# A change to a kernel

A Trainium2 kernel in raw Bass. Each change is traced through the code before it is run; then its result is given, and at the end why.

## The inputs

From the reference program:

~~~python
kernel_name = 'mk_macaron_d2_jaxref_r8_f5cf4f'
~~~

The reference program's inputs, by name, type and shape:

~~~text
L0_attn_x: float32 [16, 256, 128]
L0_attn_Wqa: float32 [128, 64]
L0_attn_Wqb: float32 [64, 128]
L0_attn_Wkva: float32 [128, 32]
L0_attn_Wkvb: float32 [32, 64]
L0_attn_Wout: float32 [128, 128]
L0_attn_bout: float32 [128]
L0_ffn_w_gate: float32 [352, 128]
L0_ffn_w_up: float32 [352, 128]
L0_ffn_w_down: float32 [128, 352]
L1_attn_Wqkv: float32 [128, 384]
L1_attn_bqkv: float32 [384]
L1_attn_Wout: float32 [128, 128]
L1_attn_bout: float32 [128]
L1_ffn_router_w: float32 [8, 128]
L1_ffn_w_gate: float32 [8, 128, 512]
L1_ffn_w_up: float32 [8, 128, 512]
L1_ffn_w_down: float32 [8, 512, 128]
~~~

## The kernel

This version passes the check below. Parts that the changes do not touch are left out, as marked.

~~~python
from contextlib import ExitStack
import numpy as np
import concourse.bass as bass
from concourse import mybir
F32 = mybir.dt.float32
BF16 = mybir.dt.bfloat16
I32 = mybir.dt.int32
ALU = mybir.AluOpType
ACT = mybir.ActivationFunctionType
AX = mybir.AxisListType
P = 128
D = 128
B, S = 16, 256
NT = B * S // P
EPS = 1e-5
I0 = 352
BLK = 16
NBX, NBH = D // BLK, I0 // BLK
HC = [(0, 128), (128, 128), (256, 96)]
EXPO, HALF = 0x7F800000, 0x00400000
BINADE, BASE = 2.0 ** 23 / 12, 2.0 ** 23 * 2 / 3
MAGIC = 1.5 * 2.0 ** 22
NUDGE = 1.0 - 2.0 ** -22
H, DH = 16, 8
SL = 64
QL, KVL = 64, 32
NEG = -1e30
NE, FF = 8, 512
FC = FF // P
GT = 4
NG = NT // GT
RING = 4
NS = 72
UN = 24
TABLES = P + 2 * P + 3 * 384
NL = NS + RING
assert NS % UN == 0 and UN % RING == 0 and NS >= (2 * NT * P + NE * (P - 1)) // P
CR = 2
ROUND = 1.5 * 2.0 ** 23
def ds(start, n):
    return slice(start, start + n) if isinstance(start, int) else bass.ds(start, n)
class Chain:
    def __init__(self, eng, sem):
        self.eng, self.sem, self.base, self.n = eng, sem, 0, 0
    def did(self, ins):
        ins.then_inc(self.sem, 1)
        self.n += 1
    def settle(self):
        self.wait_ge(self.sem, self.base + self.n)
    def wait_ge(self, sem, value):
        self.eng.wait_ge(sem, value)
    def run(self, ins):
        self.did(ins)
        self.settle()
    def enter(self, i, per_pass):
        self.start = self.base + self.n
        self.base, self.n, self.per_pass = self.start + i * per_pass, 0, per_pass
    def leave(self, passes):
        assert self.n == self.per_pass, (self.n, self.per_pass)
        self.base, self.n = self.start + passes * self.per_pass, 0
def quantise(nc, ch, src, t, cols, free=None, read=None):
    c = slice(*cols)
    b = slice(cols[0] // BLK, cols[1] // BLK)
# ... lines 64 to 66 left out
    v = nc.vector
    ch.run(v.tensor_reduce(amax, blocks, AX.X, ALU.max, apply_absolute_value=True))
    if free:
        ch.wait_ge(*free)
    ch.run(v.tensor_scalar(scale, amax, 1.0 / 6.0, 1e-12, ALU.mult, ALU.max))
    ch.run(v.reciprocal(inv, scale))
    ch.run(v.tensor_scalar(inv, inv, NUDGE * 2.0 ** 22, None, ALU.mult))
    last = v.tensor_tensor(xn.rearrange("p (n k) -> p n k", k=BLK), blocks,
                           inv.unsqueeze(2).broadcast_to([P, nb, BLK]), ALU.mult)
# ... lines 76 to 78 left out
    else:
        ch.run(last)
    ch.run(v.tensor_scalar(mg.bitcast(I32), xn.bitcast(I32), 0x7FFFFFFF, None, ALU.bitwise_and))
    ch.run(v.tensor_scalar(mg, mg, MAGIC, None, ALU.max))
    return v.scalar_tensor_tensor(xn, xn, 2.0 ** -22, mg, ALU.mult, ALU.add)
def split_bias(v, ch, k):
    ch.did(v.memset(k.bias[:, :], 0.0))
    ch.run(v.tensor_copy(k.bpart[:, :], k.bload[:, :]))
    ch.did(v.tensor_copy(k.bias[0:1, :], k.bpart[0:1, :]))
    ch.run(v.tensor_tensor(k.bload[:, :], k.bload[:, :], k.bpart[:, :], ALU.subtract))
    ch.run(v.tensor_copy(k.bpart[:, :], k.bload[:, :]))
    ch.did(v.tensor_copy(k.bias[32:33, :], k.bpart[32:33, :]))
    ch.run(v.tensor_tensor(k.bload[:, :], k.bload[:, :], k.bpart[:, :], ALU.subtract))
    return v.tensor_copy(k.bias[64:65, :], k.bload[64:65, :])
QD = 6
def dequantise(nc, out, t, cols, minus, done):
    c = slice(*cols)
    b = slice(cols[0] // BLK, cols[1] // BLK)
    nb = (cols[1] - cols[0]) // BLK
    q = t["mg"][:, c]
    nc.gpsimd.tensor_tensor(q, t["xn"][:, c], t["mg"][:, c], ALU.subtract).then_inc(minus[0], 1)
    nc.gpsimd.wait_ge(*minus)
    nc.gpsimd.tensor_tensor(out[:, c].rearrange("p (n k) -> p n k", k=BLK), q.rearrange("p (n k) -> p n k", k=BLK),
                            t["scale"][:, b].unsqueeze(2).broadcast_to([P, nb, BLK]), ALU.mult).then_inc(done, 1)
class Stats:
    def __init__(self, k):
        self.k = k
        self.var = k.sem("variances_ready")
        self.std = k.sem("square_roots_ready")
        self.ready = k.sem("statistics_ready")
# ... lines 109 to 125 left out
    def scalar(self, eng, phase):
        k = self.k
        eng.wait_ge(self.var, phase + 1)
        k.nc.scalar.activation(k.std[:, :], k.veps[:, :], ACT.Sqrt).then_inc(self.std, 1)
def bn_stats(k, tile):
    return k.nc.vector.bn_stats(k.bn[:, ds(tile, 1), :], k.X[:, ds(tile, 1), :])
def normalise(k, tile, out):
    return k.nc.vector.tensor_scalar(out, k.X[:, ds(tile, 1), :], k.mean[:, ds(tile, 1)],
                                     k.rstd[:, ds(tile, 1)], ALU.subtract, ALU.mult)
class Ffn:
    N = NT // 2
    STEPS, FIRST = N + 5, 4
    HID = 2 * D
    def __init__(self, k, run):
        self.k, self.run = k, run
        self.x0 = run * self.N
        self.q0 = run * (self.N + 2)
        self.s_xn = k.sem("ffn_xn")
        self.s_xn_read = k.sem("ffn_xn_read")
        self.s_sq = k.sem("ffn_squares")
        self.s_rounded = k.sem("ffn_rounded")
        self.s_xq = k.sem("ffn_xq")
        self.s_hq = k.sem("ffn_hq")
        self.s_xqT_ps = k.sem("ffn_xqT_ps")
        self.s_xqT = k.sem("ffn_xqT")
        self.s_gu_ps = k.sem("ffn_gu_ps")
        self.s_silu = k.sem("ffn_silu")
        self.s_h = k.sem("ffn_h")
        self.s_hqT_ps = k.sem("ffn_hqT_ps")
        self.s_hqT = k.sem("ffn_hqT")
        self.s_y_ps = k.sem("ffn_y_ps")
        self.s_added = k.sem("ffn_added")
    def has(self, i):
        return not isinstance(i, int) or 0 <= i < self.N
    def later(self, i, n=1):
        return self.run or not isinstance(i, int) or i >= n
    def walk(self, eng, fn, ch=None, per=0):
        for z in range(self.FIRST):
            fn(z, z % 2)
# ... lines 165 to 174 left out
    def vector(self, eng, ch):
        k, v = self.k, self.k.nc.vector
        x0, q0, HID = self.x0, self.q0, self.HID
        def quantised(z, p):
# ... lines 179 to 187 left out
            if h:
                eng.wait_ge(self.s_h, x0 + z - 1)
            ch.run(v.tensor_reduce(amax, blocks, AX.X, ALU.max, apply_absolute_value=True))
            if x and self.later(z, 2):
# ... lines 192 to 200 left out
        def fn(z, p):
# ... lines 202 to 211 left out
            if self.has(z - 1):
                eng.wait_ge(self.s_silu, x0 + z)
                v.tensor_tensor(k.fxh[1 - p][:, HID:k.FW].rearrange("p (a b) -> p a b", a=2), k.sg[:, :, :],
                                k.PS[:, 2:4, 0:I0], ALU.mult).then_inc(self.s_h, 1)
        self.walk(eng, fn, ch, 5)
    def add(self, eng, i):
        k, v = self.k, self.k.nc.vector
        eng.wait_ge(self.s_y_ps, self.x0 + i + 1)
        v.scalar_tensor_tensor(k.X[:, ds(2 * i, 2), :], k.PS[:, 7, 0:256].rearrange("p (a b) -> p a b", a=2),
                               0.5, k.X[:, ds(2 * i, 2), :], ALU.mult, ALU.add).then_inc(self.s_added, 1)
        eng.wait_ge(self.s_added, self.x0 + i + 1)
        for j in range(2):
            bn_stats(k, 2 * i + j)
# ... lines 225 to 227 left out
        def dequantised(c, p):
            b = slice(c.start // BLK, c.stop // BLK)
            mg = k.fmg[p][:, c]
            return g.tensor_tensor(k.xhq[:, c].rearrange("p (n k) -> p n k", k=BLK), mg.rearrange("p (n k) -> p n k", k=BLK),
                                   k.fscale[:, p, b].unsqueeze(2).broadcast_to([P, b.stop - b.start, BLK]), ALU.mult)
        def fn(z, p):
            x, h = self.has(z), self.has(z - 2)
            if x or h:
                eng.wait_ge(self.s_rounded, q0 + z + 1)
            if x:
                if self.later(z):
                    eng.wait_ge(self.s_xqT_ps, x0 + z)
                dequantised(slice(0, HID), p).then_inc(self.s_xq, 1)
            if h:
                if self.later(z - 2):
                    eng.wait_ge(self.s_hqT_ps, x0 + z - 2)
                dequantised(slice(HID, k.FW), p).then_inc(self.s_hq, 1)
        self.walk(eng, fn)
    def tensor(self, eng):
        k, t = self.k, self.k.nc.tensor
        x0, HID = self.x0, self.HID
        def fn(z, p):
# ... lines 250 to 266 left out
            if x:
                eng.wait_ge(self.s_xqT, x0 + z + 1)
                if self.later(z):
                    eng.wait_ge(self.s_h, x0 + z)
                for j in range(2):
                    for w, bank in ((0, 0), (1, 2)):
# ... lines 273 to 285 left out
    def scalar(self, eng):
        k, s = self.k, self.k.nc.scalar
        x0, q0, HID = self.x0, self.q0, self.HID
        def normalised(i, p):
            for j in range(2):
                ins = s.activation(k.fxh[p][:, j * D:(j + 1) * D], k.X[:, ds(2 * i + j, 1), :].squeeze(1), ACT.Identity,
                                   bias=k.nmr[:, ds(2 * i + j, 1)], scale=k.rstd[:, ds(2 * i + j, 1)])
            ins.then_inc(self.s_xn, 1)
        eng.wait_ge(self.k.sem("statistics_ready"), self.phase + 1)
        normalised(0, 0)
        normalised(1, 1)
        def squared(z, p):
            if self.has(z) or self.has(z - 2):
                c = slice(0 if self.has(z) else HID, k.FW if self.has(z - 2) else HID)
                eng.wait_ge(self.s_xn_read, q0 + z + 1)
                if self.has(z) and self.later(z, 2):
                    eng.wait_ge(self.s_xq, x0 + z - 1)
                if self.has(z - 4) or (self.has(z - 2) and self.run):
                    eng.wait_ge(self.s_hq, x0 + z - 3)
                s.activation(k.fmg[p][:, c], k.fxn[p][:, c], ACT.Square, scale=BINADE ** 0.5).then_inc(self.s_sq, 1)
        squared(0, 0)
        def fn(z, p):
            if self.has(z):
                eng.wait_ge(self.s_xqT_ps, x0 + z + 1)
                if self.later(z):
                    eng.wait_ge(self.s_gu_ps, x0 + z)
                s.activation(k.xqT[:, :], k.PS[:, 4, 0:256], ACT.Copy).then_inc(self.s_xqT, 1)
                if not isinstance(z, int) or z + 2 < self.N:
                    eng.wait_ge(self.s_xn_read, q0 + z + 1)
                    normalised(z + 2, p)
            squared(z + 1, 1 - p)
            if self.has(z):
                eng.wait_ge(self.s_gu_ps, x0 + z + 1)
                if self.later(z):
                    eng.wait_ge(self.s_h, x0 + z)
                s.activation(k.sg[:, :, :], k.PS[:, 0:2, 0:I0], ACT.Silu).then_inc(self.s_silu, 1)
            if self.has(z - 2):
                eng.wait_ge(self.s_hqT_ps, x0 + z - 1)
                if self.later(z - 2):
                    eng.wait_ge(self.s_y_ps, x0 + z - 2)
                s.activation(k.hqT[:, :, 0:2, :].rearrange("p a b c -> p a (b c)"), k.PS[:, 5:7, 0:256], ACT.Copy)
                s.activation(k.hqT[0:96, :, 2, :], k.PS[0:96, 5:7, 256:384], ACT.Copy).then_inc(self.s_hqT, 1)
        self.walk(eng, fn)
class Attention:
    def __init__(self, k, run, low_rank):
        self.k, self.low, self.run = k, low_rank, run
        self.b0 = run * B
        name = "attn"
        self.ORDER = self.LOW_ORDER if low_rank else self.FULL_ORDER
        self.KH = 8 if low_rank else H
        self.KP = self.KH * SL // P
        self.GV = 4 if low_rank else H
        self.W = D + (self.KH + self.GV) * DH
        self.NK0 = P if low_rank else S
        self.scale = DH ** -0.5 if low_rank else float(np.float32(1.0 / np.sqrt(D)))
        self.s_xn = k.sem(name + "_xn")
        self.s_xnT_ps = k.sem(name + "_xnT_ps")
        self.s_xnT = k.sem(name + "_xnT")
        self.s_low_ps = k.sem(name + "_low_ps")
        self.s_low = k.sem(name + "_low")
        self.s_proj_ps = k.sem(name + "_proj_ps")
        self.s_r = k.sem(name + "_r")
        self.s_v = k.sem(name + "_v")
        self.s_rope = k.sem(name + "_rope")
        self.s_split_q = k.sem(name + "_split_q")
        self.s_split_k = k.sem(name + "_split_k")
        self.s_kT = k.sem(f"attn_kT{run}")
        self.s_qT = k.sem(f"attn_qT{run}")
        self.s_go = k.sem("attn_go")
        self.s_nat_ps = k.sem(name + "_nat_ps")
        self.s_nat_read = k.sem(name + "_nat_read")
        self.s_m = k.sem(name + "_m")
        self.s_mT_ps = k.sem(name + "_mT_ps")
        self.s_mrow = k.sem(name + "_mrow")
        self.s_mput = k.sem(f"attn_mput{run}")
        self.s_s_ps = k.sem(name + "_s_ps")
        self.s_p = k.sem(name + "_p")
        self.s_pv = k.sem(name + "_pv")
        self.s_kept = k.sem(name + "_kept")
        self.s_seen = k.sem(name + "_seen")
        self.s_heads = k.sem(name + "_heads")
        self.s_back_ps = k.sem(name + "_back_ps")
        self.s_o = k.sem(name + "_o")
        self.s_oT_ps = k.sem(name + "_oT_ps")
        self.s_oT = k.sem(name + "_oT")
        self.s_y_ps = k.sem(name + "_y_ps")
        self.s_added = k.sem(name + "_added")
        self.s_pool = k.sem(name + "_pool")
        self.before, self.bank, self.cleared = None, 2, None
    LOW_ORDER = [(2, "split", 1), (5, "s", 7), (3, "nat", 2), (5, "pv", 2), (3, "nat", 3), (3, "nat", 4),
# ... lines 376 to 380 left out
    FULL_ORDER = [(5, "back"), (5, "norm"), (4, "s", 2), (3, "nat", 6), (3, "nat", 7), (4, "s", 3), (5, "oT"),
# ... lines 382 to 386 left out
    BUFFERED = ("xT", "proj", "s", "nat", "back")
    SMALL = ("low", "mT", "oT", "y")
    STEPS, FIRST, PASSES = B + 5, 7, 3
    def read(self, name, a, b):
        return {"s": (self.s_p, 8 * b + a + 1), "nat": (self.s_nat_read, 8 * b + a + 1),
                "back": (self.s_o, b + 1), "xT": (self.s_xnT, b + 1),
                "proj": (self.s_r, b + 1), "low": (self.s_low, b + 1), "mT": (self.s_mrow, b + 1),
                "oT": (self.s_oT, b + 1), "y": (self.s_added, b + 1)}[name]
    def users(self, t, names):
        for stage, name, *arg in self.ORDER:
            if name in names and (name != "low" or self.low):
                if not isinstance(t, int) or 0 <= t - stage - self.b0 < B:
                    yield name, arg[0] if arg else 0, t - stage
    def walk(self, eng, fn, ch=None, per=0):
        turn = 0
        def step(t, phase):
# ... lines 403 to 434 left out
    def later(b, n=1):
        return not isinstance(b, int) or b >= n
    def nat_cols(self):
        return [(S, P), (0, S)] if self.low else [(0, S), (S, S)]
    def s_cols(self):
        return [(P, 0, S), (0, P, P)] if self.low else [(0, 0, S), (S, 0, S)]
    def masks(self, transposed):
        k, two = self.k, lambda x: x.rearrange("p (b c) -> p b c", b=2)
        if not self.low:
            return [(lambda b: b[:, P:P + 192], k.band[:, 0:192]), (lambda b: b[:, 192:384], k.band[:, 192:384])]
        if transposed:
            return [(lambda b: two(b[:, 0:2 * P])[:, :, 0:64], two(k.causal_s[:, 0:P])),
                    (lambda b: b[:, 0:2 * P], k.causal_s[:, P:3 * P])]
        return [(lambda b: b[:, P:3 * P], k.causal_n[:, 0:2 * P]),
                (lambda b: two(b[:, P:3 * P])[:, :, 64:P], two(k.causal_n[:, 2 * P:3 * P]))]
    def masked(self, t, transposed):
        k = self.k
        for e, (cols, table) in enumerate(self.masks(transposed)):
            for u in range(2):
                rows = slice(SL * u, SL * u + SL)
                last = t.matmul(cols(k.PS[:, self.bank + u, :]), k.eye2[rows, e, :], table[rows], start=False,
                                stop=e == 1, skip_group_check=True)
        return last
    def tensor(self, eng):
        k, t = self.k, self.k.nc.tensor
        KP = self.KP
        eng.wait_ge(self.s_pool, self.run + 1)
        def fn(name, a, b, p):
            if self.before:
                eng.wait_ge(*self.before)
            if self.cleared:
                eng.wait_ge(*self.cleared)
# ... lines 467 to 471 left out
            elif name == "low" and self.low:
                eng.wait_ge(self.s_xnT, b + 1)
                t.matmul(k.PS[0:QL + KVL, 1, 0:S], k.wa[:, :], k.xnT[:, :], start=True,
                         stop=True).then_inc(self.s_low_ps, 1)
            elif name == "proj":
                if self.low:
# ... lines 478 to 558 left out
    def scalar(self, eng):
        k, s = self.k, self.k.nc.scalar
        def fn(name, a, b, p):
            if name == "xT":
                eng.wait_ge(self.s_xnT_ps, b + 1)
                if self.later(b):
                    eng.wait_ge(self.s_low_ps if self.low else self.s_proj_ps, b)
                s.activation(k.xnT[:, :], k.PS[:, self.bank, 0:S], ACT.Copy).then_inc(self.s_xnT, 1)
            elif name == "low" and self.low:
                eng.wait_ge(self.s_low_ps, b + 1)
                if self.later(b):
                    eng.wait_ge(self.s_proj_ps, b)
                s.activation(k.low[:, :], k.PS[0:QL + KVL, 1, 0:S], ACT.Copy).then_inc(self.s_low, 1)
            elif name == "proj":
                eng.wait_ge(self.s_proj_ps, b + 1)
                if self.later(b):
                    eng.wait_ge(self.s_split_q, b)
                    eng.wait_ge(self.s_split_k, b)
                    eng.wait_ge(self.s_v, b)
                s.activation(k.r0[:, :, 0:self.W], k.PS[:, self.bank:self.bank + 2, 0:self.W],
                             ACT.Copy).then_inc(self.s_r, 1)
            elif name == "mT":
                eng.wait_ge(self.s_mT_ps, b + 1)
                if self.later(b, self.b0 + 1):
                    eng.wait_ge(self.s_mput, 64 * (b - self.b0))
                s.activation(k.mrow[:, :], k.PS[0:32, 1, 0:P].bitcast(BF16), ACT.Copy).then_inc(self.s_mrow, 1)
            elif name == "s":
                eng.wait_ge(self.s_s_ps, 8 * b + a + 1)
                if a % 2 == 0 and (a >= 4 or self.later(b)):
                    eng.wait_ge(self.s_pv, 4 * b + a // 2 - 1)
                w = S + self.NK0
                s.activation(k.pt[:, a % 4, :, 0:w], k.PS[:, self.bank:self.bank + 2, 0:w], ACT.Exp,
                             scale=self.scale).then_inc(self.s_p, 1)
            elif name == "evac":
                eng.wait_ge(self.s_pv, 4 * b + 2 * a + 2)
                if a == 0 and self.later(b):
                    eng.wait_ge(self.s_back_ps, b)
                s.activation(k.heads[:, 2 * a:2 * a + 2, :], k.PS[:, 0, :].rearrange("p (g t) -> p g t", g=2),
                             ACT.Copy).then_inc(self.s_heads, 1)
            elif name == "oT":
                eng.wait_ge(self.s_oT_ps, b + 1)
                if self.later(b):
                    eng.wait_ge(self.s_y_ps, b)
                s.activation(k.oT[:, :], k.PS[:, 1, 0:S], ACT.Copy).then_inc(self.s_oT, 1)
        self.walk(eng, fn)
# ... lines 604 to 689 left out
    def gpsimd(self, eng, ch):
        k, g = self.k, self.k.nc.gpsimd
        KH, GV = self.KH, self.GV
# ... lines 693 to 696 left out
        def copy(out, x):
            return g.tensor_tensor(out, x, k.gone[:, :].unsqueeze(2).unsqueeze(3).broadcast_to(list(x.shape)), ALU.mult)
# ... lines 699 to 704 left out
        def fn(name, a, b, p):
            if name == "split" and a == 0:
# ... lines 707 to 719 left out
                g.tensor_tensor(ks[:, :, :, 1, :], dk, ks[:, :, :, 0, :], ALU.subtract).then_inc(self.s_split_k, 1)
            elif name == "stk" and a == 0:
                eng.wait_ge(self.s_r, b + 1)
                if self.later(b, 3):
                    eng.wait_ge(self.s_pv, 4 * (b - 2))
                copy(k.v[p][:, :, 0:GV, 0:DH], rv).then_inc(self.s_v, 1)
            elif name == "s" and not self.low:
                eng.wait_ge(self.s_p, 8 * b + a + 1)
                eng.sem_inc(self.s_seen, 1)
# ... lines 729 to 754 left out
class Moe:
    def __init__(self, k, name, run, last):
        self.k, self.run, self.last = k, run, last
        self.s_xn = k.sem(name + "_xn")
        self.s_xnT_ps = k.sem(name + "_xnT_ps")
        self.s_xnT = k.sem(name + "_xnT")
        self.s_lg_ps = k.sem(name + "_lg_ps")
        self.s_lg = k.sem(name + "_lg")
        self.s_e = k.sem(name + "_e")
        self.s_mask = k.sem(name + "_mask")
        self.s_rank_ps = k.sem(name + "_rank_ps")
        self.s_hot = k.sem(name + "_hot")
        self.s_list_ps = k.sem(name + "_list_ps")
        self.s_eq = k.sem(name + "_eq")
        self.s_part = k.sem(name + "_part")
        self.s_eid = k.sem(name + "_eid")
        self.s_list = k.sem(name + "_list")
        self.s_xT_ps = k.sem(name + "_xT_ps")
        self.s_xT = k.sem(name + "_xT")
        self.s_gate_ps = k.sem(name + "_gate_ps")
        self.s_silu = k.sem(name + "_silu")
        self.s_up_ps = k.sem(name + "_up_ps")
        self.s_h = k.sem(name + "_h")
        self.s_wst = k.sem(name + "_wst")
        self.s_y_ps = k.sem(name + "_y_ps")
        self.s_y = k.sem(name + "_y")
        self.s_half = k.sem(name + "_half")
        self.s_added = k.sem(name + "_added")
        self.s_stored = k.sem(name + "_stored")
        self.s_scaled = k.sem(name + "_scaled")
        self.ld0, self.st0 = run * 16 * (NS // RING + 1), run * 16 * (NS // RING)
        self.ga0 = run * 16 * (NG // RING)
        self.s_ld = [k.sem(f"moe_loaded_{i}") for i in range(RING)]
        self.s_st = [k.sem(f"moe_stored_{i}") for i in range(RING)]
        self.s_ga = [k.sem(f"moe_gathered_{i}") for i in range(RING)]
    def tensor(self, eng):
        k, t = self.k, self.k.nc.tensor
        def transposes(g):
            eng.wait_ge(self.s_xn, g + 1)
            if g >= 4:
                eng.wait_ge(self.s_xnT, g - 3)
            for j in range(GT):
                last = t.transpose(k.PS[:, g % 4, j * P:(j + 1) * P], k.xng[g][:, j, :], k.ident[:, :])
            last.then_inc(self.s_xnT_ps, 1)
        def logits(g):
            eng.wait_ge(self.s_xnT, g + 1)
            for j in range(GT):
                o = (g * GT + j) * NE
                last = t.matmul(k.PS[:, 4, o:o + NE], k.xnTg[g % 4][:, j * P:(j + 1) * P], k.rw[:, :],
                                start=True, stop=True)
            last.then_inc(self.s_lg_ps, 1)
        transposes(0)
# ... lines 807 to 811 left out
        eng.wait_ge(self.s_mask, 1)
        t.matmul(k.PS[:, 5, 0:NT * NE], k.before[:, :], k.chosen[:, :], start=True, stop=True)
        t.matmul(k.PS[:, 6, 0:NT * NE], k.onesb[:, :], k.chosen[:, :], start=True, stop=True).then_inc(self.s_rank_ps, 1)
        for g in range(NG):
            eng.wait_ge(self.s_hot, g + 1)
            eng.wait_ge(self.s_part, g + 1)
            for i in range(2 * GT):
                last = t.matmul(k.PS[:, 7, 0:2 * NL], k.hotb[:, g % 2, i, :], k.hota[:, g % 2, i, :],
                                start=g + i == 0, stop=g == NG - 1 and i == 2 * GT - 1, skip_group_check=True)
            last.then_inc(self.s_list_ps, 1)
        eng.sem_inc(self.s_y_ps, CR)
        eng.wait_ge(self.s_eid, 1)
        def expert(n):
            return t.value_load(k.eid[0:1, ds(n, 1)], min_val=0, max_val=NE - 1)
        def xT(n, r, before, back):
            eng.wait_ge(self.s_ld[r], self.ld0 + 16 * before + 16)
            if back:
                eng.wait_ge(self.s_xT, n - 1)
            t.transpose(k.PS[:, 7 * (r % 2), 0:P], k.xs[:, r, 0:D], k.ident[:, :]).then_inc(self.s_xT_ps, 1)
        def up(n, p, w):
            if w == 0:
                eng.wait_ge(self.s_xT, n + 1)
                eng.wait_ge(self.s_wst, n + 1)
                eng.wait_ge(self.s_silu, n - 1 + CR)
            else:
                eng.wait_ge(self.s_h, n - 1 + CR)
            for c in range(FC):
                last = t.matmul(k.PS[:, 1 + 2 * p + w, c * P:(c + 1) * P],
                                k.wst[:, 1 - p, w, c * P:(c + 1) * P], k.xTs[:, p, :],
                                start=True, stop=True)
            last.then_inc((self.s_gate_ps, self.s_up_ps)[w], 1)
        xT(0, 0, 0, False)
        xT(1, 1, 0, False)
        up(0, 0, 0)
        up(0, 0, 1)
        with eng.Fori(0, NS // UN) as m:
            e = expert(UN * m)
            for u in range(UN):
                i, p = UN * m + u, u % 2
                up(i + 1, 1 - p, 0)
                up(i + 1, 1 - p, 1)
                xT(i + 2, (u + 2) % RING, UN // RING * m + (u + 2) // RING, True)
                e1 = expert(i + 1) if u + 1 < UN else None
                eng.wait_ge(self.s_h, i + 1 + CR)
                eng.wait_ge(self.s_y, i + CR)
                for c in range(FC):
                    last = t.matmul(k.PS[:, 6, 0:D], k.hs[:, p, c * P:(c + 1) * P], k.wdn[:, ds(e, 1), c, :].squeeze(1),
                                    start=c == 0, stop=c == FC - 1)
                last.then_inc(self.s_y_ps, 1)
                e = e1
    def scalar(self, eng):
        k, s = self.k, self.k.nc.scalar
        for g in range(NG):
            eng.wait_ge(self.s_xnT_ps, g + 1)
            if g >= 4:
                eng.wait_ge(self.s_lg_ps, g - 3)
            s.activation(k.xnTg[g % 4], k.PS[:, g % 4, :], ACT.Copy).then_inc(self.s_xnT, 1)
        eng.wait_ge(self.s_lg, 1)
        s.activation(k.ex[:, :, :], k.lg[:, :, :], ACT.Exp).then_inc(self.s_e, 1)
        for g in range(NG):
            eng.wait_ge(self.s_eq, g + 1)
            if g >= 2:
                eng.wait_ge(self.s_list_ps, g - 1)
            for r in range(2):
                rows = slice(r * GT, r * GT + GT)
                last = s.activation(k.hota[:, g % 2, rows, NL:2 * NL], k.eqa[:, g % 2, rows, :], ACT.Copy,
                                    scale=k.lists[:, P + NL + r:P + NL + r + 1])
            last.then_inc(self.s_part, 1)
        eng.sem_inc(self.s_silu, CR)
        def weights(n, p, back):
            e = s.value_load(k.eid[0:1, ds(n, 1)], min_val=0, max_val=NE - 1)
            if back:
                eng.wait_ge(self.s_up_ps, n - 1)
            s.activation(k.wst[:, 1 - p, :, :], k.wgu[:, :, ds(e, 1), :].squeeze(2), ACT.Copy).then_inc(self.s_wst, 1)
        def xT(n, p, back):
            eng.wait_ge(self.s_xT_ps, n + 1)
            if back:
                eng.wait_ge(self.s_up_ps, n - 1)
            s.activation(k.xTs[:, p, :], k.PS[:, 7 * p, 0:P], ACT.Copy).then_inc(self.s_xT, 1)
        def silu(n, p):
            eng.wait_ge(self.s_gate_ps, n + 1)
            eng.wait_ge(self.s_h, n - 1 + CR)
            s.activation(k.sgs[:, p, :], k.PS[:, 1 + 2 * p, :], ACT.Silu).then_inc(self.s_silu, 1)
        eng.wait_ge(self.s_eid, 1)
        weights(0, 0, False)
        eng.wait_ge(self.s_list_ps, NG)
        weights(1, 1, False)
        xT(0, 0, False)
        xT(1, 1, False)
        silu(0, 0)
        with eng.Fori(0, NS // RING) as m:
            for u in range(RING):
                i, p = RING * m + u, u % 2
                silu(i + 1, 1 - p)
                weights(i + 2, p, True)
                xT(i + 2, p, True)
        for g in range(NG):
            eng.wait_ge(self.s_ga[g % RING], self.ga0 + 16 * (g // RING) + 16)
            for j in range(GT):
                for r in range(2):
                    y, t = k.yr[:, g % RING, j, r, :], g * GT + j
                    last = s.activation(y, y, ACT.Copy, scale=k.wt[:, r, t:t + 1])
            last.then_inc(self.s_scaled, 1)
    def vector(self, eng, ch):
        k, v = self.k, self.k.nc.vector
        for s, n in ((self.s_h, CR), (self.s_y, CR)):
            eng.sem_inc(s, n)
        for g in range(NG):
            for j in range(GT):
                last = normalise(k, g * GT + j, k.xng[g][:, j, :])
            last.then_inc(self.s_xn, 1)
        eng.wait_ge(self.s_lg_ps, NG)
        ends = self.route(eng, ch)
        def hot(g, u):
            if not isinstance(g, int):
                eng.wait_ge(self.s_list_ps, g - 1)
            at, n = ds(g * GT, GT), [P, 2, GT, NL]
            hotb, eqa, tiles = (x[:, u, :, :].rearrange("p (r j) c -> p r j c", r=2) for x in (k.hotb, k.eqa, k.hota))
            iota = k.iotab[:, :].unsqueeze(1).unsqueeze(1)
            tile = k.iotab[:, ds(g * GT + 2, GT)].unsqueeze(1).unsqueeze(3).broadcast_to(n)
            v.tensor_tensor(eqa, iota[:, :, :, 0:NL].broadcast_to(n), k.qab[:, :, at].unsqueeze(3).broadcast_to(n),
                            ALU.is_equal).then_inc(self.s_eq, 1)
            v.tensor_tensor(hotb, iota.broadcast_to([P, 2, GT, P]),
                            k.qb[:, :, at].unsqueeze(3).broadcast_to([P, 2, GT, P]), ALU.is_equal)
            eng.wait_ge(self.s_eq, g + 1)
            v.tensor_tensor(tiles[:, :, :, 0:NL], eqa, tile, ALU.mult).then_inc(self.s_hot, 1)
        hot(0, 0)
        hot(1, 1)
        with eng.Fori(1, NG // 2) as m:
            for u in range(2):
                hot(2 * m + u, u)
        self.experts(eng, ch, ends)
        eng.wait_ge(self.s_list_ps, NG)
        ch.run(v.tensor_copy(k.low_part[:, :], k.PS[:, 7, NL:2 * NL]))
        ch.run(v.scalar_tensor_tensor(k.row[:, :], k.PS[:, 7, 0:NL], 2.0 * P, k.low_part[:, :], ALU.mult, ALU.add))
        ch.run(v.tensor_tensor(k.dst[:, :], k.row[:, :], k.lists[:, P:P + NL], ALU.max))
        v.tensor_scalar(k.src[:, :], k.dst[:, :], 1, None, ALU.logical_shift_right).then_inc(self.s_list, 1)
        def h(n, p):
            eng.wait_ge(self.s_silu, n + 1 + CR)
            eng.wait_ge(self.s_up_ps, n + 1)
            eng.wait_ge(self.s_y_ps, n - 1 + CR)
            v.tensor_tensor(k.hs[:, p, :], k.sgs[:, p, :], k.PS[:, 2 + 2 * p, :], ALU.mult).then_inc(self.s_h, 1)
        def tiles(m):
            for u in range(RING):
                i, p = RING * m + u, u % 2
                h(i + 1, 1 - p)
                eng.wait_ge(self.s_y_ps, i + 1 + CR)
                if not isinstance(m, int) or self.run:
                    eng.wait_ge(self.s_st[u], self.st0 + 16 * m)
                v.tensor_copy(k.ys[:, u, :], k.PS[:, 6, 0:D]).then_inc(self.s_y, 1)
        h(0, 0)
        tiles(0)
        with eng.Fori(1, NS // RING) as m:
            tiles(m)
        for g in range(NG):
            eng.wait_ge(self.s_scaled, g + 1)
            tiles = k.X[:, g * GT:(g + 1) * GT, :]
            for r, sem in ((0, self.s_half), (1, self.s_added)):
                v.tensor_tensor(tiles, tiles, k.yr[:, g % RING, :, r, :], ALU.add).then_inc(sem, 1)
                eng.wait_ge(sem, g + 1)
            if not self.last:
                for j in range(GT):
                    bn_stats(k, g * GT + j)
    def route(self, eng, ch):
        k, v = self.k, self.k.nc.vector
        lg, ex, oh, kk = k.lg[:, :, :], k.ex[:, :, :], k.oh, k.key[:, :, :]
        def bc(x):
            return x.unsqueeze(2).broadcast_to([P, NT, NE])
        logits = k.PS[:, 4, 0:NT * NE].rearrange("p (t e) -> p t e", e=NE)
        ch.run(v.tensor_reduce(k.mx[:, :], logits, AX.X, ALU.max))
        v.tensor_tensor(lg, logits, bc(k.mx[:, :]), ALU.subtract).then_inc(self.s_lg, 1)
        eng.wait_ge(self.s_e, 1)
        iota = k.iota[:, :].unsqueeze(1).broadcast_to([P, NT, NE])
        src = ex
        for r in range(2):
# ... lines 987 to 997 left out
        ch.run(v.reciprocal(k.mx[:, :], k.mx[:, :]))
        ch.run(v.tensor_scalar(k.mx[:, :], k.mx[:, :], 0.5, None, ALU.mult))
        for r in range(2):
            ch.did(v.tensor_tensor(k.wt[:, r, :], k.top[:, r, :], k.mx[:, :], ALU.mult))
        eng.wait_ge(self.s_rank_ps, 1)
        a, b = k.ex, k.ex2
        tot = k.lg[:, :, :]
        ch.did(v.tensor_copy(tot, k.PS[:, 6, 0:NT * NE].rearrange("p (t e) -> p t e", e=NE)))
        ch.run(v.tensor_copy(a[:, :, :], k.PS[:, 6, 0:NT * NE].rearrange("p (t e) -> p t e", e=NE)))
        d = 1
        while d < NT:
            ch.did(v.tensor_copy(b[:, 0:d, :], a[:, 0:d, :]))
            ch.run(v.tensor_tensor(b[:, d:, :], a[:, d:, :], a[:, 0:NT - d, :], ALU.add))
            a, b, d = b, a, 2 * d
        nt, e0, e1 = k.small[:, 0, :], k.small[:, 1, :], k.small[:, 2, :]
        ch.run(v.tensor_scalar(nt, a[:, NT - 1, :], P - 1.0, 1.0 / P, ALU.add, ALU.mult))
        ch.run(v.tensor_scalar(nt, nt, -(0.5 - 1.0 / 256), ROUND, ALU.add, ALU.add))
        ch.run(v.tensor_scalar(nt, nt, ROUND, None, ALU.subtract))
        ch.run(v.tensor_copy(e0, nt))
        for d in (1, 2, 4):
            ch.did(v.tensor_copy(e1[:, 0:d], e0[:, 0:d]))
            ch.run(v.tensor_tensor(e1[:, d:], e0[:, d:], e0[:, 0:NE - d], ALU.add))
            e0, e1 = e1, e0
        ch.run(v.tensor_tensor(e1, e0, nt, ALU.subtract))
        ch.run(v.tensor_scalar(e1, e1, float(P), None, ALU.mult))
        s = a[:, :, :]
        ch.run(v.tensor_tensor(s, s, tot, ALU.subtract))
        ch.run(v.tensor_tensor(s, s, k.PS[:, 5, 0:NT * NE].rearrange("p (t e) -> p t e", e=NE), ALU.add))
        ch.run(v.tensor_tensor(s, s, e1.unsqueeze(1).broadcast_to([P, NT, NE]), ALU.add))
        for r in range(2):
            ch.run(v.tensor_tensor(kk, s, oh[:, r, :, :], ALU.mult))
            ch.run(v.tensor_reduce(k.top[:, r, :], kk, AX.X, ALU.add))
        ch.run(v.tensor_scalar(k.qa[:, :, :], k.top[:, :, :], 1.0 / P, -(0.5 - 1.0 / 256), ALU.mult, ALU.add))
        ch.run(v.tensor_scalar(k.qa[:, :, :], k.qa[:, :, :], ROUND, None, ALU.add))
        ch.did(v.tensor_scalar(k.qab[:, :, :], k.qa[:, :, :], ROUND, None, ALU.subtract))
        ch.run(v.tensor_scalar(k.qa[:, :, :], k.qa[:, :, :], ROUND, None, ALU.subtract))
        ch.run(v.scalar_tensor_tensor(k.qb[:, :, :], k.qa[:, :, :], -1.0 * P, k.top[:, :, :], ALU.mult, ALU.add))
        return e0
    def experts(self, eng, ch, e0):
        k, v = self.k, self.k.nc.vector
        ends = e0[0:1, :].unsqueeze(1).broadcast_to([1, NS + 2, NE])
        tile = k.tiles[0:1, :].unsqueeze(2).broadcast_to([1, NS + 2, NE])
        ch.run(v.tensor_tensor(k.cmp[0:1, :, :], tile, ends, ALU.is_ge))
        ch.run(v.tensor_reduce(k.eidf[0:1, :], k.cmp[0:1, :, :], AX.X, ALU.add))
        v.tensor_scalar(k.eid[0:1, :], k.eidf[0:1, :], NE - 1.0, None, ALU.min).then_inc(self.s_eid, 1)
    def gpsimd(self, eng, ch):
        k, g = self.k, self.k.nc.gpsimd
        for u in range(RING):
            if self.run:
                eng.wait_ge(self.s_ld[u], self.ld0)
        eng.wait_ge(k.sem("pad_rows_stored"), 32)
        eng.wait_ge(self.s_stored, 16 * NG)
        eng.wait_ge(self.s_list, 1)
        def gather(i):
            g.indirect_dma_start(k.xs[:, i % RING, :], None, k.rows[:, :],
                                 bass.IndirectOffsetOnAxis(ap=k.src[:, i:i + 1], axis=0)).then_inc(self.s_ld[i % RING], 16)
        for i in range(RING):
            gather(i)
        for i in range(NS):
            u = i % RING
            eng.wait_ge(self.s_xT_ps, i + 1)
            gather(i + RING)
            eng.wait_ge(self.s_y, i + 1 + CR)
            g.indirect_dma_start(k.outs, bass.IndirectOffsetOnAxis(ap=k.dst[:, i:i + 1], axis=0),
                                 k.ys[:, u, :], None).then_inc(self.s_st[u], 16)
    def sync(self, sp, out):
        k = self.k
        for g in range(NG):
            sp.wait_ge(self.s_xn, g + 1)
            sp.dma_start(k.rows[2 * P + g * GT * P:2 * P + (g + 1) * GT * P, :].rearrange("(j p) d -> p j d", p=P),
                         k.xng[g]).then_inc(self.s_stored, 16)
        for u in range(RING):
            sp.wait_ge(self.s_st[u], self.st0 + 16 * (NS // RING))
        sp.wait_ge(self.s_h, NS + 1 + CR)
        sp.wait_ge(self.s_wst, NS + 2)
        def put(g):
            if self.last:
                sp.dma_start(out[g * GT * P:(g + 1) * GT * P, :].rearrange("(t p) d -> p t d", p=P),
                             k.X[:, g * GT:(g + 1) * GT, :]).then_inc(k.sem("stored"), 16)
        for g in range(NG):
            u = g % RING
            if g >= RING:
                sp.wait_ge(self.s_added, g - RING + 1)
            o = RING * P + g * GT * P * 2
            sp.dma_start(k.yr[:, u], k.outs[o:o + GT * P * 2, :].rearrange(
                "(t p r) d -> p t (r d)", p=P, r=2)).then_inc(self.s_ga[u], 16)
            if g >= RING:
                put(g - RING)
        for g in range(NG - RING, NG):
            sp.wait_ge(self.s_added, g + 1)
            put(g)
        for u in range(RING):
            sp.wait_ge(self.s_ld[u], self.ld0 + 16 * (NS // RING) + 16)
class Core:
    def __init__(self, nc, ctx):
        self.nc, self.ctx, self.sems = nc, ctx, {}
        def sb(name, shape, dt=F32):
            return ctx.enter_context(nc.sbuf_tensor(name, shape, dt))
        self.X = sb("X", [P, NT, D])
        self.bn = sb("bn", [P, NT, 6])
        self.veps, self.mean, self.std, self.rstd, self.nt, self.nmr = (
            sb(n, [P, NT]) for n in ("veps", "mean", "std", "rstd", "nt", "nmr"))
        self.gone = sb("gone", [P, 1])
        self.ident, self.identb = sb("ident", [P, P]), sb("identb", [P, P], BF16)
        self.tables = sb("tables", [P, TABLES - P], BF16)
        self.eye2 = self.tables[:, 0:2 * P].rearrange("p (e c) -> p e c", e=2)
        self.band, self.causal_n, self.causal_s = (self.tables[:, 2 * P + 384 * i:2 * P + 384 * (i + 1)] for i in range(3))
        self.bias = sb("bias", [P, 5 * D], BF16)
# ... lines 1106 to 1149 left out
        self.xnTg = [wide[4][:, 0:GT * P], wide[4][:, GT * P:2 * GT * P],
                     self.heads_[:, 0:GT * P], self.heads_[:, GT * P:2 * GT * P]]
        self.lg, self.ex, self.ex2 = (sb(n, [P, NT, NE]) for n in ("lg", "ex", "ex2"))
        self.key, self.oh = sb("key", [P, NT, NE]), sb("oh", [P, 2, NT, NE])
        self.chosen, self.before = sb("chosen", [P, NT * NE], BF16), sb("before", [P, P], BF16)
        self.onesb = sb("onesb", [P, P], BF16)
        self.mx, self.top, self.wt = sb("mx", [P, NT]), sb("top", [P, 2, NT]), sb("wt", [P, 2, NT])
        self.iota, self.tiles = sb("iota", [P, NE]), sb("tiles", [1, NS + 2])
        self.small, self.cmp = sb("small", [P, 3, NE]), sb("cmp", [1, NS + 2, NE])
        self.eidf, self.eid = sb("eidf", [1, NS + 2]), sb("eid", [1, NS + 2], I32)
        self.lists, self.iotab = sb("lists", [P, P + NL + 2]), sb("iotab", [P, P], BF16)
        self.qa, self.qab, self.qb = sb("qa", [P, 2, NT]), sb("qab", [P, 2, NT], BF16), sb("qb", [P, 2, NT], BF16)
        self.low_part, self.row = sb("low_part", [P, NL]), sb("row", [P, NL])
        self.dst, self.src = sb("dst", [P, NL], I32), sb("src", [P, NL], I32)
        hot = self.pt[:, 0:3].rearrange("p a b c -> p (a b c)").bitcast(BF16)
        self.hotb = hot[:, 0:2 * 2 * GT * P].rearrange("p (u i c) -> p u i c", u=2, c=P)
        self.hota = hot[:, 2 * 2 * GT * P:2 * 2 * GT * (P + 2 * NL)].rearrange("p (u i c) -> p u i c", u=2, c=2 * NL)
        self.eqa = hot[:, 2 * 2 * GT * (P + 2 * NL):2 * 2 * GT * (P + 3 * NL)].rearrange("p (u i c) -> p u i c", u=2, c=NL)
        self.xs, self.ys = sb("xs", [P, RING, D]), sb("ys", [P, RING, D])
# ... lines 1169 to 1171 left out
        self.rows = nc.dram_tensor("rows", ((2 + NT) * P, D), F32, kind="Internal").ap()
        self.outs = nc.dram_tensor("outs", ((2 * NT + RING) * P, D), F32, kind="Internal").ap()
        self.PS = ctx.enter_context(nc.psum_tensor("PS", [P, 8, 512], F32))
    def sem(self, name):
        if name not in self.sems:
            self.sems[name] = self.ctx.enter_context(self.nc.semaphore(name))
        return self.sems[name]
NPH = 6
def build(nc, a, out):
    with ExitStack() as ctx:
# ... lines 1182 to 1193 left out
        ENGINES = 4
        NLOAD = 24
        def ended(eng, i):
            eng.drain().then_inc(s_phase, 1)
            eng.wait_ge(s_phase, ENGINES * (i + 1))
# ... lines 1199 to 1202 left out
            def load(dst, src):
                nonlocal n
                sp.dma_start(dst, src).then_inc(s_w if n < NW_FIRST else s_w2, 16)
                n += 1
# ... lines 1207 to 1232 left out
            load(k.tiles[:, :], a["tiles"])
# ... lines 1234 to 1297 left out
        def _(act):
            for i, ph in enumerate(kinds):
                stats.scalar(act, i)
                ph.scalar(act)
                ended(act, i)
# ... lines 1303 to 1321 left out
NW_FIRST = 6 + 1 + 2
NW_LOADS = 7 + 9 + 2 + 6 + NE
_SHAPE = (B, S, D)
def kernel(**inputs):
# ... lines 1326 to 1341 left out
    up, low = _np.triu(_np.full((P, P), NEG, f), 1), _np.tril(_np.full((P, P), NEG, f), -1)
# ... lines 1343 to 1347 left out
    arrays["iota"] = _np.tile(_np.arange(NE, dtype=f), (P, 1))
    p, c = _np.arange(P)[:, None], _np.arange(NL)[None, :]
    arrays["lists"] = _np.concatenate([_np.tile(_np.arange(P), (P, 1)), P * (c % RING) + p, 2 * p, 2 * p + 1], 1).astype(f)
    arrays["tiles"] = _np.arange(NS + 2, dtype=f).reshape(1, -1)
# ... lines 1352 to 1356 left out
    args = {n: nc.dram_tensor(f"in_{n}", x.shape, _mybir.dt.from_np(x.dtype), kind="ExternalInput").ap()
            for n, x in arrays.items()}
    out = nc.dram_tensor("out_0", (B * S, D), _mybir.dt.float32, kind="ExternalOutput").ap()
# ... lines 1360 to 1363 left out
~~~

## The check

Each version is built for the chip and then run in the instruction-level simulator with its race detector on. The run must end, and the outputs must be finite and agree with the reference within bounds. A version can fail by a data race, a semaphore race, a deadlock, NaN or inf, wrong values, a read of memory that it has not written, or a refusal by the build. The simulator fills memory that was never written with NaN and refuses most reads of bytes that still belong to an earlier tile. The race detector takes semaphore waits and drains, with what follows from them, as order. Queue order serves between TensorE's matmuls and transposes, except in the row-tile case below; on another engine it does not order a compute instruction's write after an earlier compute instruction's read, whatever the distance. It also counts as data races, when nothing orders them, two engines on one PSUM bank and 32-partition quadrant, reads included; two matmuls from different row tiles of one tiling mode into one bank and quadrant; and two Pool instructions in which different Q7 cores both read or both write the same 16 partitions, the cores being counted from each operand's start partition. A wait on an engine's compute instruction covers its earlier compute instructions. Most reads of SBUF or PSUM bytes last written under another tensor's name are refused, padding included.

## Change 1, to the kernel above

~~~diff
--- before.py
+++ after.py
@@ -30,11 +30,11 @@
 GT = 4
 NG = NT // GT
 RING = 4
-NS = 72
+NS = 71
 UN = 24
 TABLES = P + 2 * P + 3 * 384
-NL = NS + RING
-assert NS % UN == 0 and UN % RING == 0 and NS >= (2 * NT * P + NE * (P - 1)) // P
+NL = NS
+assert UN % RING == 0 and NS >= (2 * NT * P + NE * (P - 1)) // P
 CR = 2
 ROUND = 1.5 * 2.0 ** 23
 def ds(start, n):
@@ -782,7 +782,8 @@
         self.s_added = k.sem(name + "_added")
         self.s_stored = k.sem(name + "_stored")
         self.s_scaled = k.sem(name + "_scaled")
-        self.ld0, self.st0 = run * 16 * (NS // RING + 1), run * 16 * (NS // RING)
+        self.turns = [len(range(u, NS, RING)) for u in range(RING)]
+        self.t0 = [run * 16 * n for n in self.turns]
         self.ga0 = run * 16 * (NG // RING)
         self.s_ld = [k.sem(f"moe_loaded_{i}") for i in range(RING)]
         self.s_st = [k.sem(f"moe_stored_{i}") for i in range(RING)]
@@ -824,7 +825,7 @@
         def expert(n):
             return t.value_load(k.eid[0:1, ds(n, 1)], min_val=0, max_val=NE - 1)
         def xT(n, r, before, back):
-            eng.wait_ge(self.s_ld[r], self.ld0 + 16 * before + 16)
+            eng.wait_ge(self.s_ld[r], self.t0[r] + 16 * before + 16)
             if back:
                 eng.wait_ge(self.s_xT, n - 1)
             t.transpose(k.PS[:, 7 * (r % 2), 0:P], k.xs[:, r, 0:D], k.ident[:, :]).then_inc(self.s_xT_ps, 1)
@@ -844,14 +845,20 @@
         xT(1, 1, 0, False)
         up(0, 0, 0)
         up(0, 0, 1)
-        with eng.Fori(0, NS // UN) as m:
+        def has(n):
+            return not isinstance(n, int) or n < NS
+        def tiles(m):
             e = expert(UN * m)
             for u in range(UN):
                 i, p = UN * m + u, u % 2
-                up(i + 1, 1 - p, 0)
-                up(i + 1, 1 - p, 1)
-                xT(i + 2, (u + 2) % RING, UN // RING * m + (u + 2) // RING, True)
-                e1 = expert(i + 1) if u + 1 < UN else None
+                if not has(i):
+                    break
+                if has(i + 1):
+                    up(i + 1, 1 - p, 0)
+                    up(i + 1, 1 - p, 1)
+                if has(i + 2):
+                    xT(i + 2, (u + 2) % RING, UN // RING * m + (u + 2) // RING, True)
+                e1 = expert(i + 1) if u + 1 < UN and has(i + 1) else None
                 eng.wait_ge(self.s_h, i + 1 + CR)
                 eng.wait_ge(self.s_y, i + CR)
                 for c in range(FC):
@@ -859,6 +866,9 @@
                                     start=c == 0, stop=c == FC - 1)
                 last.then_inc(self.s_y_ps, 1)
                 e = e1
+        with eng.Fori(0, NS // UN) as m:
+            tiles(m)
+        tiles(NS // UN)
     def scalar(self, eng):
         k, s = self.k, self.k.nc.scalar
         for g in range(NG):
@@ -899,12 +909,20 @@
         xT(0, 0, False)
         xT(1, 1, False)
         silu(0, 0)
-        with eng.Fori(0, NS // RING) as m:
+        def has(n):
+            return not isinstance(n, int) or n < NS
+        def tiles(m):
             for u in range(RING):
                 i, p = RING * m + u, u % 2
-                silu(i + 1, 1 - p)
-                weights(i + 2, p, True)
-                xT(i + 2, p, True)
+                if has(i + 2):
+                    weights(i + 2, p, True)
+                if has(i + 1):
+                    silu(i + 1, 1 - p)
+                if has(i + 2):
+                    xT(i + 2, p, True)
+        with eng.Fori(0, NS // RING) as m:
+            tiles(m)
+        tiles(NS // RING)
         for g in range(NG):
             eng.wait_ge(self.s_ga[g % RING], self.ga0 + 16 * (g // RING) + 16)
             for j in range(GT):
@@ -951,18 +969,24 @@
             eng.wait_ge(self.s_up_ps, n + 1)
             eng.wait_ge(self.s_y_ps, n - 1 + CR)
             v.tensor_tensor(k.hs[:, p, :], k.sgs[:, p, :], k.PS[:, 2 + 2 * p, :], ALU.mult).then_inc(self.s_h, 1)
+        def has(n):
+            return not isinstance(n, int) or n < NS
         def tiles(m):
             for u in range(RING):
                 i, p = RING * m + u, u % 2
-                h(i + 1, 1 - p)
+                if not has(i):
+                    break
+                if has(i + 1):
+                    h(i + 1, 1 - p)
                 eng.wait_ge(self.s_y_ps, i + 1 + CR)
                 if not isinstance(m, int) or self.run:
-                    eng.wait_ge(self.s_st[u], self.st0 + 16 * m)
+                    eng.wait_ge(self.s_st[u], self.t0[u] + 16 * m)
                 v.tensor_copy(k.ys[:, u, :], k.PS[:, 6, 0:D]).then_inc(self.s_y, 1)
         h(0, 0)
         tiles(0)
         with eng.Fori(1, NS // RING) as m:
             tiles(m)
+        tiles(NS // RING)
         for g in range(NG):
             eng.wait_ge(self.s_scaled, g + 1)
             tiles = k.X[:, g * GT:(g + 1) * GT, :]
@@ -1044,7 +1068,7 @@
         k, g = self.k, self.k.nc.gpsimd
         for u in range(RING):
             if self.run:
-                eng.wait_ge(self.s_ld[u], self.ld0)
+                eng.wait_ge(self.s_ld[u], self.t0[u])
         eng.wait_ge(k.sem("pad_rows_stored"), 32)
         eng.wait_ge(self.s_stored, 16 * NG)
         eng.wait_ge(self.s_list, 1)
@@ -1056,7 +1080,8 @@
         for i in range(NS):
             u = i % RING
             eng.wait_ge(self.s_xT_ps, i + 1)
-            gather(i + RING)
+            if i + RING < NS:
+                gather(i + RING)
             eng.wait_ge(self.s_y, i + 1 + CR)
             g.indirect_dma_start(k.outs, bass.IndirectOffsetOnAxis(ap=k.dst[:, i:i + 1], axis=0),
                                  k.ys[:, u, :], None).then_inc(self.s_st[u], 16)
@@ -1067,9 +1092,9 @@
             sp.dma_start(k.rows[2 * P + g * GT * P:2 * P + (g + 1) * GT * P, :].rearrange("(j p) d -> p j d", p=P),
                          k.xng[g]).then_inc(self.s_stored, 16)
         for u in range(RING):
-            sp.wait_ge(self.s_st[u], self.st0 + 16 * (NS // RING))
-        sp.wait_ge(self.s_h, NS + 1 + CR)
-        sp.wait_ge(self.s_wst, NS + 2)
+            sp.wait_ge(self.s_st[u], self.t0[u] + 16 * self.turns[u])
+        sp.wait_ge(self.s_h, NS + CR)
+        sp.wait_ge(self.s_wst, NS)
         def put(g):
             if self.last:
                 sp.dma_start(out[g * GT * P:(g + 1) * GT * P, :].rearrange("(t p) d -> p t d", p=P),
@@ -1087,7 +1112,7 @@
             sp.wait_ge(self.s_added, g + 1)
             put(g)
         for u in range(RING):
-            sp.wait_ge(self.s_ld[u], self.ld0 + 16 * (NS // RING) + 16)
+            sp.wait_ge(self.s_ld[u], self.t0[u] + 16 * self.turns[u])
 class Core:
     def __init__(self, nc, ctx):
         self.nc, self.ctx, self.sems = nc, ctx, {}
~~~

### Trace

1. The hunks, in order.
- Constants: `NS = 71`, `NL = NS`, the `NS % UN == 0` assertion goes. Touches `lists`, `dst`, `src`, `hota`, `eqa`, `eid`, `tiles`.
- `Moe.__init__`: `self.turns` and `self.t0` replace `ld0`, `st0`, for semaphores `moe_loaded_*` and `moe_stored_*`.
- TensorE `xT`: waits on `self.t0[r] + 16 * before + 16`.
- TensorE loop: body becomes `tiles(m)`, guarded by `has`, with a tail `tiles(NS // UN)`. Banks 0, 7, 1-4, 6.
- ScalarE loop: `weights` moves before `silu`; guards and a tail `tiles(NS // RING)`. Buffers `wst`, `xTs`, `sgs`.
- VectorE: guards, `t0[u]`, a tail `tiles(NS // RING)`. Buffers `hs`, `ys`.
- Pool: start wait uses `t0`; `gather(i + RING)` only below NS.
- Sync: final waits become per-slot `turns`, `NS + CR`, `NS`.

2. Is 71 tiles enough? 2*NT*P = 8192, NE*(P-1) = 1016, sum 9208; 9208 // 128 = 71. The remaining assertion holds, and a sum of rounded-up expert tiles cannot exceed 71. `UN % RING` is 24 % 4 = 0.

3. Does NL = 71 break a shape? `hota` rows are 142 wide, `eqa` rows 71, both bf16, so odd offsets are still 2-byte aligned, which is the element alignment that the Trainium skill's SBUF page asks for. The list matmul writes 142 fp32 columns of bank 7, below 512. `lists` has 128 + 71 + 2 = 201 columns, built with the same NL in `kernel`; `P + NL + r` reaches the two last. `dst[:, i:i+1]` reaches i = 70 and `src` 70, because of `if i + RING < NS`. `eid` has 73 entries and indices stop at 70. Space only shrinks.

4. Slot counts. `turns` = len(range(u, 71, 4)): u=0: 18, u=1: 18, u=2: 18, u=3: 17. Gathers 0..3 and then 4..70, each once, give 18, 18, 18, 17 per slot. Stores 0..70 give the same. So `t0[u]` for run 1 is 288, 288, 288, 272, exactly what run 0 leaves, and the final SP waits agree with it.

5. TensorE loop. `Fori(0, 71 // 24)` runs m = 0, 1, covering tiles 0..47. First trip: i=0 does up(1), xT(2) with slot 2, before 0. Last loop trip: m=1, u=23, i=47: up(48), xT(49), slot 25 % 4 = 1, before 6 + 25 // 4 = 12, and 49 = 4*12 + 1. The tail m=2 begins i=48 with `expert(48)`, up(49), xT(50). At u=22, i=70: neither up(71) nor xT(72), and `e1` is None; `e` holds expert(70) from the previous turn. At u=23, i=71 breaks. `s_y_ps` ends at 2 + 71. In the loop form `e1` at u=23 is None, but the next trip reloads `e`.

6. Does moving `weights` ahead of `silu` race or deadlock? weights(i+2, p) writes `wst[:, 1 - p]`, last read by up(i, p), and waits `s_up_ps >= i+1`, which is up(i, 1) complete. up(i, ·) needs xT(i), weights(i) and silu(i-2), all earlier in ScalarE's order than weights(i+2), and VectorE's h(i-2). For i=0 it needs only the prologue. h(i-2) waits for silu(i-2), up(i-2) and y(i-4), where `s_y_ps >= n - 1 + CR` with n = i-2 means y(i-4). No cycle appears. silu(i+1) then needs up(i+1, 0), whose inputs weights(i+1) and xT(i+1) precede it. Closed.

7. ScalarE counts. Loop m = 0..16 plus tail m=17, i = 68..71: weights(70), silu(69), xT(70); then silu(70); nothing else. weights 0..70 gives `s_wst` = 71 = NS. VectorE h runs for 0..70, so `s_h` = 2 + 71 = NS + CR. The SP waits can be met, and by exactly the last increments.

8. VectorE `ys`. The write is `v.tensor_copy(k.ys[:, u, :], k.PS[:, 6, 0:D])`. The reader of the same slot four tiles earlier is the Pool-issued store, `k.ys[:, u, :], None).then_inc(self.s_st[u], 16)`. The guard between them is `if not isinstance(m, int) or self.run: eng.wait_ge(self.s_st[u], self.t0[u] + 16 * m)`.
For run 0: tiles(0) has an integer m and skips the wait, which is harmless as no store has read the same slot before. Fori(1, 17) has a register m and waits 16*m: at m=1 for store 0, at m=16 for store 60 in slot 0. The new call is `tiles(NS // RING)` = tiles(17), where m is a Python integer and `self.run` is 0. The condition is false and no wait is emitted. Copies 68, 69 and 70 then overwrite slots 0, 1, 2, read by stores 64, 65, 66.

9. Does something else order them? Copy 68 waits for `s_h`-side work and `s_y_ps >= 71`, thus y(68). TensorE's chain for y(68) includes `s_y >= 68 + CR`, meaning copy 67, and `s_ld` for its rows. Gather 68 is issued by Pool after the instruction that issued store 64? At Pool trip i=64 gather(68) comes before store 64; later gathers 69 and 70 come after stores 64 and 65 were issued. Issue is not completion: the DMA page of the Trainium skill says two DMAs are not ordered by queue or engine and that only the full completion count shows the transfer is over. The only waits on `s_st` are VectorE's and SP's end waits. VectorE's last wait on slot 0 in run 0 is 16*16 = 256, which is store 60. Store 64 raises it to 272, which nobody awaits before copy 68. Nothing orders the read of `ys[:, 0]` against the overwrite.

10. For run 1 the condition is true: slot 0 waits 288 + 272 = 560, store 64 of that run. That run is sound here. The phase list in `build` is left out, but `run * 16 * n` and the `if self.run` tests presuppose a run 0.

11. Pool and PSUM. gather(i+4) waits `s_xT_ps >= i+1`, so `xs[:, r]` has been read. Bank 6 is guarded by `s_y`. Neither adds a fault.

12. Ranking: the unguarded `ys` overwrite in run 0 exists on every schedule as a missing order, while counts, shapes and progress agree elsewhere. The forecast is a data race between store DMAs 64 to 66 and the VectorE copies 68 to 70.

Verdict before the run: it fails with a data race (chance of passing: 4 in 100).

### Result

The version failed with a data race.

~~~text
RaceCondition: Single-core race (core 0)
WRITE(ys) without proper synchronization with prior op READ(ys) that updates moe_stored_2 to 272, but this WRITE only waited on moe_stored_2 >= 256. The prior op is SDMA packets on SWDGE queue 0 (qPoolDynamic) engines 0,1,2,3,4,5,6,7,8,9,10,11,12,13,14,15 (#137 on engine 0).
Prior Instruction I-1466 :  PL DMACopy out=[dt.float32@outs_set:[[128, 8704], [1, 128]]] in=[dt.float32@ys_set+256:[[512, 128], [1, 128]], dt.int32@dst_set+66:[[71, 128], [1, 1]], R[Pool_last_index_1464]] queue=qPoolDynamic mode=Copy oob_is_err=True cce_op=AluOpType.bypass single_packet=False ant_dge_precooked=False  update:S[moe_stored_2]+=16
Current Instruction I-4730 : DVE TensorCopy wait:S[moe0_y_ps]>=73 out=[dt.float32@ys_set+256:[[512, 128], [1, 128]]] in=[dt.float32@PS_set+3072:[[4096, 128], [1, 128]]]  update:S[moe0_y]++1
~~~

## Trying a fix

Step 8 found this. The message shows its slot 2: `dst_set+66` is store 66, raising `moe_stored_2` to 272, and `moe0_y_ps` >= 73 marks copy 70, whose engine waited only for 256. The integer argument of `tiles(NS // RING)` skips the wait; it must reach 272.

~~~diff
--- before.py
+++ after.py
@@ -980,5 +980,5 @@
                     h(i + 1, 1 - p)
                 eng.wait_ge(self.s_y_ps, i + 1 + CR)
-                if not isinstance(m, int) or self.run:
+                if not isinstance(m, int) or m or self.run:
                     eng.wait_ge(self.s_st[u], self.t0[u] + 16 * m)
                 v.tensor_copy(k.ys[:, u, :], k.PS[:, 6, 0:D]).then_inc(self.s_y, 1)
~~~

With m = 17, copies 68 to 70 wait for 272 on slots 0 to 2, which stores 64 to 66 reach after copies 64 to 66 alone, so no cycle forms. `tiles(0)` in run 0 still skips the wait, and run 1 keeps its waits. Stores 68 to 70 follow these waits, so their increments do not race. The remaining risk is a second fault hidden behind this one, in the reordered ScalarE loop or a left-out line; the counts of steps 4 and 7 hold. Chance of passing: 90 in 100.

The patched version passed the check.

The run confirms that the restored wait lets the version end with correct values, a result that was not checked on a chip. The patch cures the fault: copy 70 now waits for store 66. For copies 68 and 69 it adds little order, since the completion of gather 70 likely covered stores 64 and 65. No part of the change is given up, and the printed code shows no second place to mend.

## Why change 1 failed

The deciding rule comes from the message, and the Trainium skill's DMA page agrees: a wait that stops short of a transfer's full completion count does not by itself show that the transfer is over. Before the change, `Fori` reached every turn after the first, where m is a register and the wait is emitted. A chip would be exposed too (not run): a delayed store 66 could send tile 70's values to tile 66's rows.

The trace in hindsight. Step 8 decided it. Step 9 is false in "Nothing orders the read of `ys[:, 0]` against the overwrite": TensorE runs `xT(70)` before y(68), so copy 68 follows the completion of gather 70, which Pool issues after stores 64 and 65. Within one ring a later packet's write comes after an earlier packet's read, which likely covers both stores and explains why the message names slot 2. No gather of run 0 follows store 66. Step 12 is false for the same reason in "store DMAs 64 to 66 and the VectorE copies 68 to 70": the exposed pair is store 66 and copy 70. The patched version passed with the tail counts and the moved `weights` in place, which settles the doubts about them for the simulator.

To carry over. When the last turns of a hardware loop are peeled into a call with a Python integer, evaluate each `isinstance(m, int)` guard for that integer, and check whether a wait meant to be skipped only on the first turn vanishes there too.
